# A change to a kernel

A Trainium2 kernel in raw Bass for eight cores. Each change is traced through the code before it is run; then its result is given, and at the end why.

## The inputs

From the reference program:

~~~python
kernel_name = 'mk_decoder_preln_d1_seqx_r4_973a48'
~~~

The reference program's inputs, by name, type and shape, before any split over the cores:

~~~text
x: float32 [8, 512, 256]
ctx_1024: float32 [8, 512, 256]
L0_attn_W_in: float32 [768, 256]
L0_attn_W_out: float32 [256, 256]
L0_attn_f_w1: float32 [2, 64, 1]
L0_attn_f_b1: float32 [2, 64]
L0_attn_f_w2: float32 [2, 256, 64]
L0_attn_f_b2: float32 [2, 256]
L0_xattn_ifgate_w: float32 [16, 768]
L0_xattn_ifgate_b: float32 [16]
L0_xattn_outnorm_w: float32 [256]
L0_ffn_W1: float32 [1024, 256]
L0_ffn_b1: float32 [1024]
L0_ffn_W2: float32 [256, 1024]
L0_ffn_b2: float32 [256]
~~~

## The kernel

This version passes the check below. Parts that the changes do not touch are left out, as marked.

~~~python
from contextlib import ExitStack
import numpy as np
from concourse import mybir
F32 = mybir.dt.float32
F32R = mybir.dt.float32r
BF16 = mybir.dt.bfloat16
ALU = mybir.AluOpType
ACT = mybir.ActivationFunctionType
AX_X = mybir.AxisListType.X
P = 128
CORES = 8
L, D = 512, 256
NT = L // P
KT = D // P
HALF = L // 2
ORDER, HID = 2, 64
NFFT = 2 * L
FJ = 4
WORKED = (1, 0, 2, 3)
MATS = 12
NS = 2 * FJ
FC = NS * P
LN_EPS = 1e-5
NH, DH = 8, 32
# ... lines 25 to 33 left out
FF = 1024
# ... lines 35 to 64 left out
def transform_tables():
    slot = np.arange(FJ * P)
    k = np.where(slot < P, 4 * slot, np.where(slot < HALF, 4 * (slot - P) + 2, 2 * (slot - HALF) + 1)).astype(np.float64)
    k_sin = k.copy()
    k_sin[0] = NFFT // 2
    n = np.arange(HALF) + 0.5
    waves = [np.cos(2 * np.pi / NFFT * np.outer(n, k)), np.sin(2 * np.pi / NFFT * np.outer(n, k_sin))]
    parts = [[(w[:P] + w[:P - 1:-1]) / 2, (w[:P] - w[:P - 1:-1]) / 2] for w in waves]
    mats = [(parts[cs][s], j) for j in range(FJ) for cs in range(2) for s in second_folds(j, cs)]
    fwd = np.stack([m[:, j * P:(j + 1) * P] for m, j in mats], axis=1)
    w = np.full(FJ * P, 2.0 / NFFT)
    w[0] = 1.0 / NFFT
    inv = np.stack([(m * w)[:, j * P:(j + 1) * P].T for m, j in mats], axis=1)
    m = np.arange(HALF)
    hc = np.cos(2 * np.pi / NFFT * np.outer(m, k))
    hs = np.sin(2 * np.pi / NFFT * np.outer(m, k))
    nyq = np.cos(np.pi * m)[:, None]
    sums = np.concatenate([hc[:, :HALF], hs[:, HALF:], nyq, 0 * nyq], axis=1)
    hs[:, 0] = 0.0
# ... lines 84 to 92 stand in the diff
    fwd, inv, sums, diffs, fsum = transform_tables()
    line = np.linspace(0.0, 1.0, L, dtype=np.float32)
    time = np.zeros((P, 11), np.float32)
    for i in range(2):
        m = np.arange(i * P, (i + 1) * P)
        time[:, 2 * i] = line[m]
        time[:, 2 * i + 1] = line[np.minimum(L - m, L - 1)]
    time[:, 4] = line[HALF]
    time[1:, 5], time[1:, 6] = 1.0, -1.0
    time[0, 7:11] = 1.0, -1.0, 1.0, 0.0
    s, t = np.arange(P)[:, None], np.arange(P)[None, :]
    mask = np.tile(np.where(s <= t, 0.0, NEG), (1, 2)).astype(np.float32)
    causal = (s <= t).astype(np.float32)
    head = np.arange(P)[:, None] // DH == np.arange(GV)[None, :] // V1
    heads = (head / np.sqrt(DH)).astype(np.float32)
    pick = np.zeros((P, NH, 2, P), np.float32)
# ... lines 109 to 113 left out
class Own:
    def __init__(self, eng, sem):
        self.eng, self.sem, self.n = eng, sem, 0
    def mark(self, ins):
        self.n += 1
        ins.then_inc(self.sem, 1)
    def then(self, ins):
        self.mark(ins)
        self.eng.wait_ge(self.sem, self.n)
def decoder_layer(nc, t_in, c_in, out):
    main = ExitStack()
    with main:
        def put(stack, name, shape, dt=F32):
            return stack.enter_context(nc.sbuf_tensor(name, shape, dt))
        def sb(name, shape, dt=F32):
            return put(main, name, shape, dt)
        def sem(name):
            return main.enter_context(nc.semaphore(name))
        bank = [main.enter_context(nc.psum_tensor(f"bank{i}", [P, 512], F32)) for i in range(8)]
# ... lines 133 to 135 left out
        rb = sb("rb", [P, NT, D])
        ob = sb("ob", [P, NT, D])
# ... lines 138 to 146 left out
        awake = sb("awake", [P, L], BF16)
        onesrow = sb("onesrow", [NH, L])
# ... lines 149 to 152 left out
        gb = sb("gb", [1, 2 * NH])
        gain = sb("gain", [P, D])
        gain1 = sb("gain1", [P, D])
        b1c = sb("b1c", [P, FT])
        b2c = sb("b2c", [P, D])
        w1n = sb("w1n", [P, KT * FF])
# ... lines 159 to 165 stand in the diff
        ctx = sb("ctx", [P, NT, D])
        k_t = sb("k_t", [P, KT, L])
        k_z = sb("k_z", [P, HT, KT, L])
        cv = sb("cv", [P, NT, NH, V1])
        mx2 = sb("mx2", [P, L], F32R)
        pick = sb("pick", [P, NH, 2, P], F32R)
        aw2 = sb("aw2", [P, 2, P], F32R)
        mask = sb("mask", [P, HALF], BF16)
# ... lines 174 to 181 stand in the diff
        xn_t = put(pa, "xn_t", [P, KT, L])
        xf = put(pa, "xf", [P, 2, KT, 2, P])
        xff = put(pa, "xff", [P, 2, KT, 2, P])
        vg = put(pa, "vg", [P, 2, 2, 2, D])
        vf2 = put(pa, "vf2", [P, 2, 2, D])
        g2 = put(pa, "g2", [P, KT, L])
        eo = put(pa, "eo", [P, 2, 2, D])
        minus = put(pa, "minus", [P, 2, D])
        ypm = vf2
        v2 = put(pa, "v2", [P, KT, L])
        pw = ExitStack()
        time = put(pw, "time", [P, 11])
        midway = put(pw, "midway", [P, 2])
# ... lines 195 to 197 left out
        sums = put(pw, "sums", [P, 2, L + 2])
        diffs = put(pw, "diffs", [P, 2, L])
# ... lines 200 to 229 left out
        pmat = put(pb, "pmat", [P, NH, L])
# ... lines 231 to 238 left out
        x3h = put(pc, "x3h", [P, KT, L], F32R)
        x3l = put(pc, "x3l", [P, KT, L], F32R)
        ff = put(pc, "ff", [P, 4, HALF])
        ffh = put(pc, "ffh", [P, 4, HALF], F32R)
        ffl = put(pc, "ffl", [P, 4, HALF], F32R)
        pc.close()
        own_v, own_p = sem("own_v"), sem("own_p")
        s_ldx = [sem(f"s_ldx{i}") for i in range(2)]
        s_ldf, s_ldsum, s_lddif, s_ldw2, s_win, s_fwd, s_inv, s_wout = (sem(n) for n in (
# ... lines 248 to 254 stand in the diff
            "s_midp", "s_mid", "s_fs", "s_fsa", "s_fsv", "s_filt", "s_filta"))
        s_var, s_rstd = sem("s_var"), sem("s_rstd")
        s_xn, s_tp, s_xt, s_xtv, s_xf = sem("s_xn"), sem("s_tp"), sem("s_xt"), sem("s_xtv"), sem("s_xf")
        s_vp, s_va, s_vv = sem("s_vp"), sem("s_va"), sem("s_vv")
        s_f, s_m, s_fu, s_specc, s_specs, s_first, s_b = (sem(n) for n in (
            "s_f", "s_m", "s_fu", "s_specc", "s_specs", "s_first", "s_b"))
        s_e1, s_e2 = sem("s_e1"), sem("s_e2")
        s_gm, s_gmp, s_vsum, s_v1 = sem("s_gm"), sem("s_gmp"), sem("s_vsum"), sem("s_v1")
        s_g2p, s_g2 = sem("s_g2p"), sem("s_g2")
        s_minus, s_eo, s_v2, s_v2p, s_op, s_res = (sem(n) for n in ("s_minus", "s_eo", "s_v2", "s_v2p", "s_op", "s_res"))
        s_gathered = sem("s_gathered")
        s_qs, s_qp, s_qr, s_qa, s_qc, s_quant = (sem(n) for n in ("s_qs", "s_qp", "s_qr", "s_qa", "s_qc", "s_quant"))
        s_qn, s_qtp, s_qt, s_qtv, s_gp, s_th = (sem(n) for n in ("s_qn", "s_qtp", "s_qt", "s_qtv", "s_gp", "s_th"))
        s_fabs, s_fexp, s_fln, s_gi, s_lsg, s_rowi, s_rowf = (sem(n) for n in (
            "s_fabs", "s_fexp", "s_fln", "s_gi", "s_lsg", "s_rowi", "s_rowf"))
        s_sc, s_sca, s_scv, s_scm, s_aw, s_awh, s_mx, s_ms, s_split, s_aw0 = (sem(n) for n in (
            "s_sc", "s_sca", "s_scv", "s_scm", "s_aw", "s_awh", "s_mx", "s_ms", "s_split", "s_aw0"))
        s_ek, s_ent, s_en, s_vs, s_st, s_bd, s_ip, s_in = (sem(n) for n in (
            "s_ek", "s_ent", "s_en", "s_vs", "s_st", "s_bd", "s_ip", "s_in"))
        s_dx, s_ed, s_pm, s_pmp, s_pv, s_num, s_numa, s_sq, s_ng = (sem(n) for n in (
            "s_dx", "s_ed", "s_pm", "s_pmp", "s_pv", "s_num", "s_numa", "s_sq", "s_ng"))
        s_rms, s_rln, s_rf, s_rb = sem("s_rms"), sem("s_rln"), sem("s_rf"), sem("s_rb")
        s_x3, s_xp, s_xh, s_xl, s_fp, s_fr, s_flp, s_fl, s_fo, s_ob = (sem(n) for n in (
# ... lines 278 to 291 left out
        def weighed(n):
            i, h = n // TWINS, 2 * (n % TWINS)
            two, hs = slice(i * HALF, (i + 1) * HALF), slice(h, h + 2)
            return pmat[:, hs, two], sc[:, hs, two], edec[:, hs]
        @block.sync
        def _(sp):
            sp.dma_start(fwb[:].rearrange("p a n -> p (a n)"), t_in["f_wb"].partition_broadcast(P)).then_inc(s_ldf, 16)
            sp.dma_start(time[:], c_in["time"]).then_inc(s_ldf, 16)
            sp.dma_start(sums[:], c_in["sums"]).then_inc(s_ldsum, 16)
            x = t_in["x"].rearrange("(i t p) d -> i p t d", i=2, p=P)
# ... lines 302 to 311 stand in the diff
            sp.dma_start(w1n[:].rearrange("p (k n) -> p k n", k=KT),
                         t_in["w1_t"].rearrange("(k p) n -> p k n", p=P)).then_inc(s_w1, 16)
            sp.dma_start(w2n[:].rearrange("p (f n) -> p f n", f=FT),
                         t_in["w2_t"].rearrange("(f p) n -> p f n", p=P)).then_inc(s_w2, 16)
            sp.dma_start(wout[:], t_in["w_out_t"].rearrange("(k p) n -> p k n", p=P)).then_inc(s_wout, 16)
            sp.dma_start(wg[:], t_in["gate_t"].rearrange("(k p) n -> p k n", p=P)).then_inc(s_gate, 16)
            sp.dma_start(gb[:], t_in["gate_b"].unsqueeze(0)).then_inc(s_gate, 16)
            sp.dma_start(k_t[:], t_in["ctx_t"].rearrange("(k p) t -> p k t", p=P)).then_inc(s_keys, 16)
            sp.wait_ge(s_kzero, 1)
            for j in range(HT):
                rows = slice(j * DH, (j + 1) * DH)
                sp.dma_start(k_z[rows, j], t_in["ctx_t"].rearrange("(k p) t -> p k t", p=P)[rows]).then_inc(s_keys, 16)
            sp.dma_start(ctx[:], t_in["ctx"].rearrange("(t p) d -> p t d", p=P)).then_inc(s_ctx, 16)
            sp.dma_start(causal[:], c_in["causal"]).then_inc(s_causal, 16)
            sp.dma_start(heads[:], c_in["heads"]).then_inc(s_late, 16)
            sp.dma_start(gain[:], t_in["norm_w"].partition_broadcast(P)).then_inc(s_late, 16)
            sp.dma_start(b2c[:], t_in["b2"].partition_broadcast(P)).then_inc(s_late, 16)
            sp.dma_start(b1c[:], t_in["b1"].rearrange("(f p) -> p f", p=P),
                         allow_slow_non_contiguous=True).then_inc(s_late, 16)
            for i, tiles in enumerate(RESULTS):
                sp.wait_ge(s_ob, i + 1)
                sp.dma_start(out.rearrange("(t p) d -> p t d", p=P)[:, tiles], ob[:, tiles]).then_inc(s_out, 16)
            sp.wait_ge(s_out, 16 * len(RESULTS))
# ... lines 335 to 341 stand in the diff
            own.then(pool.memset(half[:], -0.5))
            pool.memset(rounder[:], -ROUND)
            pool.memset(ones[:], 1.0)
            def inverse_root(n, i, two):
                pool.wait_ge(s_var, n)
# ... lines 347 to 350 left out
                    pool.wait_ge(s_b, g - 1)
                m = prod[:, g % 2]
                pool.tensor_tensor(spec[:, g % 2, 0], m[:, 0], m[:, 1], ALU.subtract).then_inc(s_specc, 1)
            inverse_root(1, 0, slice(0, 2))
            inverse_root(2, 0, slice(2, 4))
# ... lines 356 to 361 stand in the diff
            pool.tensor_tensor(wkv[:], wg[:, KT:2 * KT], wg[:, 2 * KT:3 * KT], ALU.add).then_inc(s_wkv, 1)
            pool.wait_ge(s_gm, 1)
            pool.tensor_tensor(gm[:, 2], eo[:, 0], vg[:, 1, 1], ALU.mult).then_inc(s_gmp, 1)
            pool.wait_ge(s_gmp, 1)
            pool.wait_ge(s_gm, 2)
            pool.tensor_tensor(eo[:, 0], gm[:, 0], gm[:, 1], ALU.add).then_inc(s_vsum, 1)
            pool.memset(cv[:, :, :, DH:V1], 1.0)
            for j in range(FJ):
                spectrum(FJ + j)
            pool.wait_ge(s_eo, 3)
            pool.wait_ge(s_g2, KT)
            n, to = conv_tokens(2), gated_tokens(2)
            own.then(pool.tensor_tensor(ypm[:, 1, :, n], eo[:, 0, :, n], eo[:, 1, :, n], ALU.subtract))
            pool.tensor_tensor(v2[:, :, to], ypm[:, 1, :, n], g2[:, :, to], ALU.mult).then_inc(s_v2p, 1)
            inverse_root(3, 1, slice(1, 3))
            inverse_root(4, 1, slice(0, NT, 3))
# ... lines 378 to 380 left out
            pool.tensor_scalar(gain1[:], gain[:], 1.0, None, ALU.add).then_inc(s_gain, 1)
            pool.wait_ge(s_gain, 1)
            def masked(h):
                pool.wait_ge(s_sca, SCALAR_SCORES.index(h) + 1)
                pool.tensor_tensor(sc[:, h].rearrange("p (c t) -> p c t", c=NT), sc[:, h].rearrange("p (c t) -> p c t", c=NT),
                                   causal[:].unsqueeze(1).to_broadcast([P, NT, P]), ALU.mult).then_inc(s_scm, 1)
# ... lines 387 to 396 left out
            pool.tensor_tensor(msum[:], lf[:], mx[:], ALU.add).then_inc(s_ms, 1)
            pool.wait_ge(s_en, 1)
            pool.wait_ge(s_ms, 1)
            def weighted(c):
                i0 = c * (c + 1) // 2
                w = en[:, i0:i0 + c + 1].unsqueeze(3).to_broadcast([P, c + 1, NH, V1])
                pool.tensor_tensor(vs[:, i0:i0 + c + 1], cv[:, 0:c + 1], w, ALU.mult).then_inc(s_vs, 1)
            def weigh_all(n0, n1):
                for n in range(n0, n1):
                    if n in POOL_DECAYS:
# ... lines 407 to 410 left out
                        pool.tensor_tensor(to, score, decay, ALU.mult).then_inc(s_pmp, 1)
# ... lines 412 to 415 left out
            pool.tensor_scalar(floor[:], en[:, PAIRS + NT - 1:NEN], DEN_EPS, None, ALU.add).then_inc(s_floor, 1)
            def gained(i):
# ... lines 418 to 420 left out
                two = slice(2 * i, 2 * i + 2)
                pool.tensor_tensor(ng[:, two], num[:, two, :, 0:DH], gain1[:].rearrange("p (h e) -> p h e", h=NH).unsqueeze(1)
                                   .to_broadcast([P, 2, NH, DH]), ALU.mult).then_inc(s_ng, 1)
            def residual_bias(i):
                two = slice(2 * i, 2 * i + 2)
                pool.tensor_tensor(rb[:, two], res3[:, two], b2c[:].unsqueeze(1).to_broadcast([P, 2, D]), ALU.add).then_inc(s_rb, 1)
            gained(0)
            weigh_all(7, 8)
            inverse_root(5, 2, slice(0, 2))
            gained(1)
            for n in range(POOL_FF):
                pool.wait_ge(s_fr, n + 1)
                pool.tensor_tensor(ffl[:, n % 4], ff[:, n % 4], ffh[:, n % 4].bitcast(F32), ALU.subtract).then_inc(s_flp, 1)
            inverse_root(6, 2, slice(2, 4))
            residual_bias(0)
# ... lines 436 to 441 stand in the diff
            act.wait_ge(s_feat, 2)
            act.activation(feat[:, 2:5], feat[:, 2:5], ACT.Silu).then_inc(s_silu, 1)
# ... lines 444 to 476 stand in the diff
            def second_differences(o):
                for pm in range(2):
                    act.wait_ge((s_b if pm else (s_e1, s_e2)[o]), (o + 1) * FJ if pm else 1)
                    if o == 0:
                        act.activation(minus[:, pm], bank[pm][:, D:2 * D], ACT.Copy).then_inc(s_minus, 1)
                    else:
                        act.activation(minus[:, pm].rearrange("p (k n) -> p k n", k=KT),
                                       bank[4 + pm][:].rearrange("p (k s n) -> p k s n", k=KT, s=2)[:, :, 1],
                                       ACT.Copy).then_inc(s_minus, 1)
            def first_slot(o):
                n = WORKED.index(0)
                g = o * FJ + n
# ... lines 489 to 500 stand in the diff
                act.activation(wn[:], wn[:], ACT.Copy, bias=ROUND, scale=qrec[:, i:i + 1]).then_inc(s_qa, 1)
            def take_off(i, wn, wq):
                act.wait_ge(s_qc, i + 1)
                act.activation(wq[:], wn[:], ACT.Identity, bias=rounder[:]).then_inc(s_quant, 1)
            scale_round(0, w1n)
            first_slot(1)
            second_differences(1)
            scale_round(1, w2n)
            take_off(0, w1n, w1q)
            for i, t in enumerate(UNFOLDED):
                act.wait_ge(s_gathered, i + 1)
                act.activation(res2[:, t], bank[PROJECTED_BANKS[i]][:, 0:D], ACT.Copy).then_inc(s_res, 1)
            for i in range(2):
                act.wait_ge(s_qtp, 2 * i + 1)
                act.activation(q_t[:, 0, i * HALF:(i + 1) * HALF], bank[(6, 4)[i]][:, i * HALF:(i + 1) * HALF], ACT.Copy).then_inc(s_qt, 1)
            act.wait_ge(s_gp, 1)
            act.activation(th[:], bank[3][:, 0:NT * 2 * NH].rearrange("p (c n) -> p c n", c=NT), ACT.Tanh, scale=1.0 / CAP).then_inc(s_th, 1)
            act.preload_act_table_set("natural_log_exp_and_others")
            act.wait_ge(s_fabs, 1)
            act.activation(fexp[:], fabs[:], ACT.Exp, scale=-1.0).then_inc(s_fexp, 1)
            act.wait_ge(s_fexp, 1)
            act.activation(fln[:], fexp[:], ACT.Ln, bias=ones[:, 0:1]).then_inc(s_fln, 1)
            def scores(h):
                act.wait_ge(s_sc, h + 1)
                act.activation(sc[:, h], bank[SCORE_BANKS[h % HT]][:], ACT.Copy, scale=float(DH) ** -0.5).then_inc(s_sca, 1)
            scores(2)
            act.wait_ge(s_aw, 1)
            for c in range(2):
                act.activation(aw2[2 * DH * c:2 * DH * c + NH],
                               aw[:].rearrange("h (i c s) -> h i c s", i=2, c=2)[:, :, c], ACT.Copy).then_inc(s_awh, 1)
# ... lines 531 to 534 left out
            for c in range(NT - 1):
                i0 = c * (c + 1) // 2
                last = act.activation(ek[:, i0:i0 + c + 1].rearrange("h c s -> h (c s)"), aw[:, 0:(c + 1) * P], ACT.Exp,
                                      bias=nmx[:, c:c + 1])
# ... lines 539 to 548 left out
            act.activation(en[:, 0:PAIRS], bank[2][:, 0:PAIRS * NH].rearrange("p (n r) -> p n r", r=NH), ACT.Copy).then_inc(s_en, 1)
            decays(2)
            decays(3)
            for c in range(1, NT):
                act.activation(ek[:, PAIRS + c - 1], mx[:, c * P:(c + 1) * P], ACT.Exp, scale=-1.0,
                               bias=mx[:, c * P - 1:c * P])
            act.wait_ge(s_ms, 1)
            act.activation(ek[:, PAIRS + NT - 1:NEN].rearrange("h c s -> h (c s)"), msum[:], ACT.Exp,
                           scale=-1.0).then_inc(s_ek, 1)
# ... lines 558 to 563 left out
            act.activation(num[:, 0], bank[4][:, 0:HV].rearrange("p (h e) -> p h e", h=NH), ACT.Copy).then_inc(s_numa, 1)
            act.wait_ge(s_numa, 1)
            squares(0, slice(0, 1)).then_inc(s_sq, 1)
            act.wait_ge(s_ent, 2)
            act.activation(en[:, PAIRS:NEN], bank[2][:, PAIRS * NH:NEN * NH].rearrange("p (n r) -> p n r", r=NH),
                           ACT.Copy).then_inc(s_en, 1)
            decays(5)
            def guess(i):
# ... lines 572 to 575 left out
                act.activation(tiny[:, 6, two], tiny[:, 5, two], ACT.Exp, scale=-0.5).then_inc(s_rf, 1)
            squares(1, slice(1, 2)).then_inc(s_sq, 1)
# ... lines 578 to 580 left out
            def upper(i):
                two = slice(i * HALF, (i + 1) * HALF)
                for k in range(KT):
                    act.wait_ge(s_xp, 2 * i + k + 1)
                    act.activation(x3h[:, k, two], bank[X3_BANKS[i][k]][:, two], ACT.Copy).then_inc(s_xh, 1)
# ... lines 586 to 588 left out
            squares(3, slice(3, 4)).then_inc(s_sq, 1)
            act.wait_ge(s_late, 64)
            for n in range(FF_STEPS):
# ... lines 592 to 600 left out
                act.activation(ff[:, n % 4], bank[b][:, 0:HALF], ACT.Relu, bias=b1c[:, f:f + 1]).then_inc(s_fr, 1)
        @block.tensor
        def _(pe):
            def stay_awake(n, where):
                for _ in range(n):
                    pe.matmul(bank[where][:], awake[:, 0:P], awake[:], start=True, stop=True)
            pe.wait_ge(s_awake, 1)
            stay_awake(10, 7)
            pe.wait_ge(s_ldsum, 16)
            for i in range(2):
                pe.wait_ge(s_fold, i + 1)
                last = pe.matmul(bank[0][:], fold[:, 0, i], sums[:, i, 0:L], start=(i == 0), stop=(i == 1))
            last.then_inc(s_fs, 1)
            pe.matmul(bank[2][:, 0:2], feat[:, 4], time[:, 7:9], start=True, stop=True).then_inc(s_midp, 1)
            pe.wait_ge(s_lddif, 16)
            for i in range(2):
                pe.matmul(bank[1][:], fold[:, 1, i], diffs[:, i], start=(i == 0), stop=False, skip_group_check=True)
            nyquist = bank[1][:, HALF:HALF + 2]
# ... lines 619 to 628 stand in the diff
                pe.wait_ge(s_xn, t + 1)
                for k in range(KT):
                    last = pe.transpose(bank[3 + k][:, t * P:(t + 1) * P], xn[:, t, k * P:(k + 1) * P], ident[:])
# ... lines 632 to 654 stand in the diff
                    pe.wait_ge(s_fu, g - 1)
                for cs in (1, 0) if o else (0, 1):
                    if o and n == 0:
                        pe.wait_ge(s_v1, 2 - part(j, cs))
                    folds = second_folds(j, cs)
                    for i, u in enumerate(folds):
# ... lines 661 to 663 left out
            def part(j, cs):
                return cs if j < FJ // 2 else 1 - cs
            def backward1(n):
                j = WORKED[n]
                if j == 0:
                    pe.wait_ge(s_first, 1)
                for cs in range(2) if j < FJ // 2 else (1, 0):
                    pe.wait_ge(s_specs if cs else s_specc, n + 1)
                    for i, u in enumerate(second_folds(j, cs)):
                        last = pe.matmul(bank[part(j, cs)][:, u * D:(u + 1) * D], inv[:, matrix(j, cs) + i],
                                         spec[:, n % 2, cs], start=(n == 0), stop=(n == FJ - 1),
                                         skip_group_check=True)
                    if n == FJ - 1 and part(j, cs) == 0:
                        last.then_inc(s_e1, 1)
                last.then_inc(s_b, 1)
            def backward2(n):
# ... lines 680 to 682 left out
                for cs in range(2) if j < FJ // 2 else (1, 0):
                    pe.wait_ge(s_specs if cs else s_specc, FJ + n + 1)
                    folds, m = second_folds(j, cs), matrix(j, cs)
                    for k in range(KT):
                        last = pe.matmul(bank[4 + part(j, cs)][:, k * HALF + folds[0] * P:k * HALF + (folds[-1] + 1) * P],
                                         spec[:, n % 2, cs, k * P:(k + 1) * P],
                                         inv[:, m:m + len(folds)].rearrange("p s a -> p (s a)"),
                                         start=(n == 0 and k == 0), stop=(n == FJ - 1), skip_group_check=True)
                    if n == FJ - 1 and part(j, cs) == 0:
                        last.then_inc(s_e2, 1)
                last.then_inc(s_b, 1)
            def gate2(k):
                for c in range(KT):
                    last = pe.matmul(bank[2 + k][:], win[:, c, 2 * D + k * P:2 * D + (k + 1) * P], xn_t[:, c],
                                     start=(c == 0), stop=(c == KT - 1))
                last.then_inc(s_g2p, 1)
            def magnitude(i, where):
                pe.wait_ge(s_qs, i + 1)
                pe.matmul(bank[where][:, 0:2], ones[:], qsum[:, i:i + 1].to_broadcast([P, 2]), start=True, stop=True).then_inc(s_qp, 1)
            pe.wait_ge(s_va, 2)
            pe.wait_ge(s_vv, 2)
# ... lines 704 to 729 stand in the diff
                    last = pe.matmul(bank[3][:, c * 2 * NH:(c + 1) * 2 * NH], src[:, k, c * P:(c + 1) * P], w[:, k],
# ... lines 731 to 737 stand in the diff
            pe.matmul(bank[3][:, 0:NT * 2 * NH], onesrow[0:1, 0:P], gb[0:1].unsqueeze(1).to_broadcast([1, NT, 2 * NH]),
                      start=True, stop=False, skip_group_check=True)
            gates(False, 0)
            forward(1, 0)
# ... lines 742 to 750 stand in the diff
                backward2(j)
            pe.wait_ge(s_wout, 16)
            pe.wait_ge(s_qr, 2)
            pe.wait_ge(s_fu, 2 * FJ)
            for i, t in enumerate(UNFOLDED):
                pe.matmul(bank[PROJECTED_BANKS[i]][:, 0:D], ident[:], res[:, t], start=True, stop=False)
            for i, t in enumerate(UNFOLDED):
                if t == 2:
                    pe.wait_ge(s_v2p, 1)
                else:
                    pe.wait_ge(s_v2, 1 + sum(u != 2 for u in UNFOLDED[:i]))
# ... lines 762 to 766 left out
            for i, t in enumerate(UNFOLDED):
# ... lines 768 to 789 left out
            def rows(src, where):
# ... lines 791 to 797 left out
            rows(gi, 6).then_inc(s_rowi, 1)
            scores(2)
            pe.wait_ge(s_lsg, 1)
            rows(lsg, 2).then_inc(s_rowf, 1)
# ... lines 802 to 934 left out
        def _(dve):
            own = Own(dve, own_v)
            dve.memset(awake[:], 0.0).then_inc(s_awake, 1)
# ... lines 938 to 950 left out
            def variances(i, tiles):
                dve.tensor_scalar(var[:, i, tiles], mv[:, i, tiles, 1], LN_EPS, None, ALU.add).then_inc(s_var, 1)
# ... lines 953 to 959 left out
            def normalise(n, i, src, dst, done, two):
                dve.wait_ge(s_rstd, n)
                for t in range(NT)[two]:
                    dve.tensor_scalar(dst[:, t], src[:, t], mv[:, i, t, 0:1], rstd[:, i, t:t + 1],
                                      ALU.subtract, ALU.mult).then_inc(done, 1)
            dve.wait_ge(s_silu, 1)
            dve.scalar_tensor_tensor(fold[:, 0, 0], feat[:, 1], time[:, 5:6], feat[:, 0], ALU.mult, ALU.add)
            dve.scalar_tensor_tensor(fold[:, 1, 0], feat[:, 1], time[:, 6:7], feat[:, 0], ALU.mult, ALU.add).then_inc(s_fold, 1)
            dve.wait_ge(s_silu, 2)
            dve.tensor_tensor(fold[:, 0, 1], feat[:, 2], feat[:, 3], ALU.add)
            dve.tensor_tensor(fold[:, 1, 1], feat[:, 2], feat[:, 3], ALU.subtract).then_inc(s_fold, 1)
            for i in range(2):
                dve.wait_ge(s_ldx[i], 16)
# ... lines 973 to 984 stand in the diff
            dve.wait_ge(s_xt, 1)
            for pm, op in enumerate((ALU.add, ALU.subtract)):
                dve.tensor_tensor(xf[:, pm, :, 0], xn_t[:, :, 0:P], xn_t[:, :, L - 1:L - 1 - P:-1], op)
                dve.tensor_tensor(xf[:, pm, :, 1], xn_t[:, :, HALF - 1:P - 1:-1], xn_t[:, :, HALF:HALF + P], op).then_inc(s_xf, 1)
# ... lines 989 to 1017 stand in the diff
                both = bank[6 + g % 2][:].rearrange("p (a d) -> p a d", a=2)
                m = prod[:, g % 2]
                dve.tensor_tensor(m[:, 0:2], both, filt[:, o, j:j + FJ + 1:FJ], ALU.mult).then_inc(s_m, 1)
                dve.tensor_tensor(m[:, 2], xs, filt[:, o, j], ALU.mult)
                dve.tensor_tensor(m[:, 3], xc, filt[:, o, FJ + j], ALU.mult).then_inc(s_fu, 1)
# ... lines 1023 to 1025 left out
                dve.tensor_tensor(spec[:, g % 2, 1], m[:, 2], m[:, 3], ALU.add).then_inc(s_specs, 1)
            def scale(i, where):
                dve.wait_ge(s_qp, i + 1)
                own.then(dve.tensor_scalar(qden[:, i:i + 1], bank[where][:, 0:1], 1.0 / (FF * D), Q_EPS, ALU.mult, ALU.add))
                dve.reciprocal(qrec[:, i:i + 1], qden[:, i:i + 1]).then_inc(s_qr, 1)
            def clip(i, wn):
                dve.wait_ge(s_qa, i + 1)
                dve.tensor_scalar(wn[:], wn[:], ROUND + 1.0, ROUND - 1.0, ALU.min, ALU.max).then_inc(s_qc, 1)
            def unfold(plus, minus, near, far):
                own.mark(dve.tensor_tensor(near, plus, minus, ALU.add))
                own.then(dve.tensor_tensor(far, plus, minus, ALU.subtract))
            def unfold_tokens(pm):
                dve.wait_ge(s_minus, pm + 1)
                unfold(bank[pm][:, 0:D], minus[:, pm], eo[:, pm, 0], eo[:, pm, 1])
            def unfold_channels(pm, far):
                n = slice(HALF - 1, P - 1, -1) if far else slice(0, P)
                dve.tensor_tensor(eo[:, pm, :, n], bank[4 + pm][:].rearrange("p (k s n) -> p k s n", k=KT, s=2)[:, :, 0],
                                  minus[:, pm].rearrange("p (k n) -> p k n", k=KT),
                                  ALU.subtract if far else ALU.add).then_inc(s_eo, 1)
            def joined(t):
                n = conv_tokens(t)
                own.mark(dve.tensor_tensor(ypm[:, t // 2, :, n], eo[:, 0, :, n], eo[:, 1, :, n], ALU.add if t < 2 else ALU.subtract))
            def gated(t):
                n, to = conv_tokens(t), gated_tokens(t)
                dve.tensor_tensor(v2[:, :, to], ypm[:, t // 2, :, n], g2[:, :, to], ALU.mult).then_inc(s_v2, 1)
# ... lines 1051 to 1065 stand in the diff
            dve.tensor_tensor(gm[:, 1], eo[:, 1], vg[:, 1, 1], ALU.mult).then_inc(s_gm, 1)
            own.then(dve.tensor_tensor(gm[:, 3], eo[:, 1], vg[:, 0, 1], ALU.mult))
            dve.wait_ge(s_gmp, 1)
            own.then(dve.tensor_tensor(eo[:, 1], gm[:, 2], gm[:, 3], ALU.add))
            fold_again(1)
# ... lines 1071 to 1076 stand in the diff
            scale(1, 2)
            clip(0, w1n)
            dve.wait_ge(s_minus, 3)
            unfold_channels(0, True)
            unfold_channels(0, False)
            dve.wait_ge(s_minus, 4)
            dve.wait_ge(s_g2, KT)
# ... lines 1084 to 1115 left out
            for i in range(2):
                dve.wait_ge(s_qtp, 2 * i + 2)
                dve.tensor_copy(q_t[:, 1, i * HALF:(i + 1) * HALF], bank[(7, 5)[i]][:, i * HALF:(i + 1) * HALF]).then_inc(s_qtv, 1)
            clip(1, w2n)
            def scores(h):
                dve.wait_ge(s_sc, h + 1)
                dve.scalar_tensor_tensor(sc[:, h].rearrange("p (c t) -> p c t", c=NT),
                                         bank[SCORE_BANKS[h % HT]][:].rearrange("p (c t) -> p c t", c=NT), float(DH) ** -0.5,
                                         causal[:].unsqueeze(1).to_broadcast([P, NT, P]), ALU.mult, ALU.mult).then_inc(s_scv, 1)
# ... lines 1125 to 1128 left out
            dve.scalar_tensor_tensor(fabs[:], fone[:], -1.0, fone[:], ALU.mult, ALU.max).then_inc(s_fabs, 1)
            dve.tensor_scalar(gi[:], th[:, :, 0:NH], CAP, None, ALU.mult).then_inc(s_gi, 1)
# ... lines 1131 to 1137 left out
            dve.tensor_tensor(lsg[:], fmin[:], fone[:], ALU.add).then_inc(s_lsg, 1)
# ... lines 1139 to 1146 left out
            dve.tensor_scalar(nmx[:], mx[:, P - 1::P], -1.0, None, ALU.mult).then_inc(s_mx, 1)
# ... lines 1148 to 1153 left out
            def own_heads(i):
                cs = (slice(0, 1), slice(1, 3))[i]
                for k in range(KT):
                    dve.wait_ge(s_st, KT * i + k + 1)
                    dve.tensor_tensor(bd[:, k, cs], bank[k][:, cs.start * GV:cs.stop * GV].rearrange("p (c e) -> p c e", e=GV),
                                      heads[:].unsqueeze(1).to_broadcast([P, cs.stop - cs.start, GV]), ALU.mult).then_inc(s_bd, 1)
            def from_states(i):
                cs = (slice(0, 1), slice(1, 3))[i]
                for k in range(KT):
# ... lines 1163 to 1165 left out
                    dve.tensor_tensor(inter[:, cs, hs], bank[k][:, cs.start * GV:cs.stop * GV].rearrange(
                        "p (c h e) -> p c h e", h=HT, e=V1), w, ALU.mult).then_inc(s_in, 1)
                dve.wait_ge(s_in, KT * (i + 1))
            def numerators(c):
                dve.wait_ge(s_pv, c + 1)
                dve.tensor_tensor(num[:, c], bank[(4, 5, 6, 2)[c]][:, 0:HV].rearrange("p (h e) -> p h e", h=NH),
                                  inter[:, c - 1], ALU.add).then_inc(s_num, 1)
# ... lines 1173 to 1178 left out
            def mean_squares(i, two):
# ... lines 1180 to 1182 left out
                dve.scalar_tensor_tensor(v[:, two], ms[:, two], 1.0 / DH, d2[:, two], ALU.mult, ALU.add).then_inc(s_rms, 1)
# ... lines 1184 to 1203 left out
            def result(tiles):
# ... lines 1205 to 1208 left out
                dve.tensor_tensor(ob[:, tiles], rb[:, tiles], bank[4 + i][:, n].rearrange("p (t d) -> p t d", d=D),
                                  ALU.add).then_inc(s_ob, 1)
            low, high = slice(0, 2), slice(2, 4)
            def weigh_all(n0, n1):
                for n in range(n0, n1):
                    if n not in POOL_DECAYS:
# ... lines 1215 to 1218 left out
                        dve.scalar_tensor_tensor(to, decay, BOUND, score, ALU.min, ALU.mult).then_inc(s_pm, 1)
# ... lines 1220 to 1260 left out
def kernel(x, ctx_1024, L0_attn_W_in, L0_attn_W_out, L0_attn_f_w1, L0_attn_f_b1, L0_attn_f_w2, L0_attn_f_b2,
# ... lines 1262 to 1268 left out
    f_w2b = np.stack([np.concatenate([w2[0], b2[0], rest]), np.concatenate([b2[1], rest, w2[1]])])
# ... lines 1270 to 1277 left out
    dram = lambda name, a, kind="ExternalInput": nc.dram_tensor(name, a.shape, mybir.dt.from_np(a.dtype), kind=kind).ap()
    t_in = {n: dram(f"in_{n}_dram", a) for n, a in per_core[0].items()}
    c_in = {n: dram(f"table_{n}_dram", a) for n, a in consts.items()}
# ... lines 1281 to 1286 left out
~~~

## The check

Each version is built for the chip and then run in the instruction-level simulator with its race detector on. The run must end, and the outputs must be finite and agree with the reference within bounds. A version can fail by a data race, a semaphore race, a deadlock, NaN or inf, wrong values, a read of memory that it has not written, or a refusal by the build. The simulator fills memory that was never written with NaN and refuses most reads of bytes that still belong to an earlier tile.

## Change 1, to the kernel above

~~~diff
--- before.py
+++ after.py
@@ -84,9 +84,8 @@
     diffs = np.concatenate([hc[:, HALF:], hs[:, :HALF]], axis=1)
     tile = lambda a: a.reshape(HALF // P, P, -1).transpose(1, 0, 2)
     t = np.arange(L)
-    full_c, full_s = np.cos(2 * np.pi / NFFT * np.outer(t, k)).sum(0), np.sin(2 * np.pi / NFFT * np.outer(t, k)).sum(0)
-    full_s[0] = np.cos(np.pi * t).sum()
-    fsum = np.concatenate([full_c, full_s])[None]
+    full_s = np.sin(2 * np.pi / NFFT * np.outer(t, k)).sum(0)
+    fsum = full_s[HALF:].reshape(2, P).T
     f = lambda a: np.ascontiguousarray(a, dtype=np.float32)
     return f(fwd), f(inv), f(tile(sums)), f(tile(diffs)), f(fsum)
 def tables():
@@ -159,7 +158,6 @@
         w2n = sb("w2n", [P, FT * D])
         w1q = sb("w1q", [P, KT * FF], F32R)
         w2q = sb("w2q", [P, FT * D], F32R)
-        qpart = sb("qpart", [P, 2, 4])
         qsum = sb("qsum", [P, 2])
         qden = sb("qden", [P, 2])
         qrec = sb("qrec", [P, 2])
@@ -174,8 +172,11 @@
         causal = sb("causal", [P, P])
         heads = sb("heads", [P, GV])
         pa = ExitStack()
-        fspec = put(pa, "fspec", [P, ORDER, FC])
-        fw2 = put(pa, "fw2", [P, ORDER, D])
+        fspec = put(pa, "fspec", [P, FC])
+        fw2 = put(pa, "fw2", [P, D])
+        fb2 = put(pa, "fb2", [P, ORDER, D])
+        fb0 = put(pa, "fb0", [1, ORDER, D])
+        fsum = put(pa, "fsum", [P, 2])
         filt = put(pa, "filt", [P, ORDER, NS, D])
         fwd = put(pa, "fwd", [P, MATS, P])
         inv = put(pa, "inv", [P, MATS, P])
@@ -248,7 +249,8 @@
             "s_ldf", "s_ldsum", "s_lddif", "s_ldw2", "s_win", "s_fwd", "s_inv", "s_wout"))
         s_ctx, s_keys, s_gate, s_w1, s_w2, s_late, s_causal, s_cast, s_out = (sem(n) for n in (
             "s_ctx", "s_keys", "s_gate", "s_w1", "s_w2", "s_late", "s_causal", "s_cast", "s_out"))
-        s_awake, s_ident, s_rows0, s_kzero = (sem(n) for n in ("s_awake", "s_ident", "s_rows0", "s_kzero"))
+        s_awake, s_ident, s_kzero = (sem(n) for n in ("s_awake", "s_ident", "s_kzero"))
+        s_ldb2, s_ldfs, s_fb0, s_fixed, s_biased = (sem(n) for n in ("s_ldb2", "s_ldfs", "s_fb0", "s_fixed", "s_biased"))
         s_wkv, s_gain, s_floor = sem("s_wkv"), sem("s_gain"), sem("s_floor")
         s_feat, s_silu, s_fold = sem("s_feat"), sem("s_silu"), sem("s_fold")
         s_midp, s_mid, s_fs, s_fsa, s_fsv, s_filt, s_filta = (sem(n) for n in (
@@ -302,10 +304,9 @@
             for i in range(2):
                 sp.dma_start(res[:, 2 * i:2 * i + 2], x[i]).then_inc(s_ldx[i], 16)
             sp.dma_start(diffs[:], c_in["diffs"]).then_inc(s_lddif, 16)
-            sp.dma_start(fw2[:], t_in["f_w2b"].rearrange("o p d -> p o d")).then_inc(s_ldw2, 16)
-            sp.wait_ge(s_rows0, 1)
-            sp.dma_start(fspec[HID:HID + 1, 0], c_in["fsum"]).then_inc(s_ldw2, 16)
-            sp.dma_start(fspec[0:1, 1], c_in["fsum"]).then_inc(s_ldw2, 16)
+            for o in range(ORDER):
+                rows = slice(o * HID, (o + 1) * HID)
+                sp.dma_start(fw2[rows], t_in["f_w2b"][o, rows]).then_inc(s_ldw2, 16)
             sp.dma_start(win[:], t_in["w_in_t"].rearrange("(k p) n -> p k n", p=P)).then_inc(s_win, 16)
             sp.dma_start(fwd[:], c_in["fwd"]).then_inc(s_fwd, 16)
             sp.dma_start(inv[:], c_in["inv"]).then_inc(s_inv, 16)
@@ -335,7 +336,6 @@
         @block.gpsimd
         def _(pool):
             own = Own(pool, own_p)
-            pool.memset(fspec[:], 0.0).then_inc(s_rows0, 1)
             own.then(pool.memset(ident[:], 0.0))
             pool.affine_select(out=ident[:], in_=ident[:], compare_op=ALU.not_equal, fill=1.0, base=0,
                                pattern=[[-1, P]], channel_multiplier=1).then_inc(s_ident, 1)
@@ -356,6 +356,11 @@
             pool.memset(k_z[:], 0.0).then_inc(s_kzero, 1)
             pool.dma_start(pick[:], c_in["pick"]).then_inc(s_cast, 16)
             pool.dma_start(mask[:], c_in["mask"]).then_inc(s_cast, 16)
+            pool.wait_ge(s_ldb2, 32)
+            pool.tensor_scalar(fb0[:], fb2[0:1], float(L), None, ALU.mult).then_inc(s_fb0, 1)
+            pool.wait_ge(s_fb0, 1)
+            pool.wait_ge(s_filta, ORDER)
+            pool.tensor_tensor(filt[0:1, :, 0], filt[0:1, :, 0], fb0[:], ALU.add).then_inc(s_fixed, 1)
             for j in range(FJ):
                 spectrum(j)
             pool.wait_ge(s_gate, 32)
@@ -436,6 +441,9 @@
             residual_bias(1)
         @block.scalar
         def _(act):
+            for o in range(ORDER):
+                act.dma_start(fb2[:, o], t_in["f_w2b"][o, HID - o * HID].partition_broadcast(P)).then_inc(s_ldb2, 16)
+            act.dma_start(fsum[:], c_in["fsum"]).then_inc(s_ldfs, 16)
             act.preload_act_table_set("silu_and_others")
             act.wait_ge(s_feat, 1)
             act.activation(feat[:, 0:2], feat[:, 0:2], ACT.Silu).then_inc(s_silu, 1)
@@ -444,33 +452,31 @@
             act.wait_ge(s_midp, 1)
             act.activation(midway[:], bank[2][:, 0:2], ACT.Copy).then_inc(s_mid, 1)
             act.wait_ge(s_fs, 1)
-            act.wait_ge(s_rows0, 1)
             act.wait_ge(s_mid, 1)
             sines = 3 * HALF
-            for o in range(ORDER):
-                rows = slice(o * HID, (o + 1) * HID)
-                plus, minus_ = midway[rows, 0:1], midway[rows, 1:2]
-                act.activation(fspec[rows, o, 0:P], bank[0][rows, 0:P], ACT.Identity, bias=plus)
-                act.activation(fspec[rows, o, P:HALF], bank[0][rows, P:HALF], ACT.Identity, bias=minus_)
-                act.activation(fspec[rows, o, sines:FC:2], bank[0][rows, HALF:L:2], ACT.Identity, bias=plus)
-                act.activation(fspec[rows, o, sines + 1:FC:2], bank[0][rows, HALF + 1:L:2], ACT.Identity,
-                               bias=minus_).then_inc(s_fsa, 1)
+            plus, minus_ = midway[:, 0:1], midway[:, 1:2]
+            act.activation(fspec[:, 0:P], bank[0][:, 0:P], ACT.Identity, bias=plus)
+            act.activation(fspec[:, P:HALF], bank[0][:, P:HALF], ACT.Identity, bias=minus_)
+            act.activation(fspec[:, sines:FC:2], bank[0][:, HALF:L:2], ACT.Identity, bias=plus)
+            act.activation(fspec[:, sines + 1:FC:2], bank[0][:, HALF + 1:L:2], ACT.Identity, bias=minus_).then_inc(s_fsa, 1)
             act.wait_ge(s_tp, 1)
             act.activation(xn_t[:, 0], bank[3][:], ACT.Copy).then_inc(s_xt, 1)
-            def filter_copy(o, i, where):
-                act.wait_ge(s_filt, NS // 2 * o + i + 1)
-                act.activation(filt[:, o, 2 * i:2 * i + 2], bank[where][:].rearrange("p (n d) -> p n d", d=D),
-                               ACT.Copy).then_inc(s_filta, 1)
+            def filter_copy(i, n, banks):
+                act.wait_ge(s_filt, n)
+                for o, where in enumerate(banks):
+                    act.activation(filt[:, o, 2 * i:2 * i + 2], bank[where][:].rearrange("p (n d) -> p n d", d=D),
+                                   ACT.Copy).then_inc(s_filta, 1)
+            def magnitudes(i, wn):
+                act.wait_ge((s_w1, s_w2)[i], 16)
+                act.activation((ob, rb)[i][:].rearrange("p t d -> p (t d)").bitcast(BF16), wn[:], ACT.Abs, accum_out=qsum[:, i:i + 1]).then_inc(s_qs, 1)
             def values_gate(i, where):
                 act.wait_ge(s_vp, i + 1)
                 act.activation(vg[:, i // 2, 1], bank[where][:].rearrange("p (a d) -> p a d", a=2),
                                ACT.Copy).then_inc(s_va, 1)
-            filter_copy(0, 0, 5)
-            filter_copy(0, 1, 6)
+            filter_copy(0, 1, (5, 6))
             values_gate(0, 0)
             values_gate(2, 2)
-            filter_copy(0, 2, 7)
-            filter_copy(0, 3, 4)
+            filter_copy(2, 2, (4, 5))
             def gate_copy(k):
                 act.wait_ge(s_g2p, k + 1)
                 act.activation(g2[:, k], bank[2 + k][:], ACT.Copy).then_inc(s_g2, 1)
@@ -489,12 +495,12 @@
                 act.wait_ge(s_specc, g + 1)
                 act.wait_ge(s_specs, g + 1)
                 act.activation(spec[0:1, n % 2], prod[0:1, n % 2, 0:2], ACT.Copy).then_inc(s_first, 1)
+            first_slot(0)
+            magnitudes(0, w1n)
+            second_differences(0)
             gate_copy(0)
-            first_slot(0)
-            second_differences(0)
             gate_copy(1)
-            for i, where in enumerate((5, 4, 3, 2)):
-                filter_copy(1, i, where)
+            magnitudes(1, w2n)
             act.activation(identb[:], ident[:], ACT.Copy)
             def scale_round(i, wn):
                 act.wait_ge(s_qr, i + 1)
@@ -619,10 +625,12 @@
             for i in range(2):
                 pe.matmul(nyquist, fold[:, 0, i], sums[:, i, L:L + 2], start=False, stop=False, skip_group_check=True)
             pe.matmul(nyquist, feat[:, 4], time[:, 9:11], start=False, stop=True, skip_group_check=True).then_inc(s_fs, 1)
-            def filters(o, i, where):
+            def filters(i, banks):
                 for n in range(2 * i, 2 * i + 2):
-                    last = pe.matmul(bank[where][:, (n % 2) * D:(n % 2 + 1) * D], fspec[:, o, n * P:(n + 1) * P], fw2[:, o],
-                                     start=True, stop=True)
+                    for o, where in enumerate(banks):
+                        rows = slice(o * HID, (o + 1) * HID)
+                        last = pe.matmul(bank[where][:, (n % 2) * D:(n % 2 + 1) * D], fspec[rows, n * P:(n + 1) * P], fw2[rows],
+                                         start=True, stop=True, tile_position=(rows.start, 0))
                 last.then_inc(s_filt, 1)
             pe.wait_ge(s_ident, 1)
             for t in range(NT):
@@ -632,23 +640,21 @@
                     if t == NT - 1:
                         last.then_inc(s_tp, 1)
             pe.wait_ge(s_fsa, 1)
-            pe.wait_ge(s_ldw2, 48)
-            filters(0, 0, 5)
-            pe.wait_ge(s_fsv, 1)
-            filters(0, 1, 6)
+            pe.wait_ge(s_ldw2, 32)
+            filters(0, (5, 6))
             pe.wait_ge(s_win, 16)
             for i in range(4):
                 pm, gate = i // 2, i % 2 == 0
                 pe.wait_ge(s_xf, i + 1)
                 if i == 1:
-                    pe.wait_ge(s_fsv, ORDER)
+                    pe.wait_ge(s_fsv, 1)
                 for u in range(2):
                     for k in range(KT):
                         last = pe.matmul(bank[i][:, u * D:(u + 1) * D], (xf if gate else xff)[:, pm, k, u],
                                          win[:, k, D:2 * D] if gate else win[:, k, 0:D], start=(k == 0), stop=(k == KT - 1))
                 last.then_inc(s_vp, 1)
-            filters(0, 2, 7)
-            filters(0, 3, 4)
+            pe.wait_ge(s_filta, 1)
+            filters(2, (4, 5))
             def forward(o, n):
                 g, j = o * FJ + n, WORKED[n]
                 if g >= 2:
@@ -704,26 +710,21 @@
             pe.wait_ge(s_filta, 2)
             pe.wait_ge(s_fwd, 16)
             forward(0, 0)
-            pe.wait_ge(s_filta, 3)
             forward(0, 1)
-            gate2(0)
+            filters(1, (2, 3))
+            pe.wait_ge(s_filta, 4)
+            filters(3, (4, 5))
             pe.wait_ge(s_inv, 16)
             backward1(0)
             forward(0, 2)
             backward1(1)
             forward(0, 3)
             backward1(2)
-            pe.wait_ge(s_filta, 4)
+            backward1(3)
+            pe.wait_ge(s_biased, 2 * ORDER)
+            gate2(0)
+            gate2(1)
             magnitude(0, 4)
-            pe.wait_ge(s_fsa, ORDER)
-            filters(1, 0, 5)
-            backward1(3)
-            gate2(1)
-            pe.wait_ge(s_qr, 1)
-            filters(1, 1, 4)
-            pe.wait_ge(s_g2, 2)
-            filters(1, 2, 3)
-            filters(1, 3, 2)
             def gates(q, c):
                 src, w = (q_t, wg) if q else (k_t, wkv)
                 for k in range(KT):
@@ -731,7 +732,7 @@
                                      start=False, stop=(q and k == KT - 1),
                                      skip_group_check=True)
                 return last
-            pe.wait_ge(s_filta, 7)
+            pe.wait_ge(s_g2, KT)
             pe.wait_ge(s_wkv, 1)
             pe.wait_ge(s_keys, 16 * (1 + HT))
             pe.wait_ge(s_gate, 32)
@@ -742,9 +743,9 @@
             forward(1, 1)
             for c in range(1, NT):
                 gates(False, c)
-            pe.wait_ge(s_filta, 8)
             magnitude(1, 2)
             forward(1, 2)
+            pe.wait_ge(s_qr, 1)
             backward2(0)
             forward(1, 3)
             for j in range(1, FJ):
@@ -973,12 +974,8 @@
                 token_stats(0, res, slice(2 * i, 2 * i + 2))
             for i in range(2):
                 normalise(1 + i, 0, res, xn, s_xn, slice(2 * i, 2 * i + 2))
-            dve.wait_ge(s_rows0, 1)
             dve.wait_ge(s_fs, 2)
-            def spectrum_copy(o):
-                rows = slice(o * HID, (o + 1) * HID)
-                dve.tensor_copy(fspec[rows, o, HALF:3 * HALF], bank[1][rows, :]).then_inc(s_fsv, 1)
-            spectrum_copy(0)
+            dve.tensor_copy(fspec[:, HALF:3 * HALF], bank[1][:]).then_inc(s_fsv, 1)
             dve.wait_ge(s_tp, 2)
             dve.tensor_copy(xn_t[:, 1], bank[4][:]).then_inc(s_xtv, 1)
             dve.wait_ge(s_xtv, 1)
@@ -989,29 +986,36 @@
                 dve.wait_ge(s_xf, 2 * pm + 1)
                 dve.tensor_tensor(xff[:, pm, :, 0], xf[:, pm, :, 0], xf[:, pm, :, 1], ALU.add)
                 dve.tensor_tensor(xff[:, pm, :, 1], xf[:, pm, :, 0], xf[:, pm, :, 1], ALU.subtract).then_inc(s_xf, 1)
-                if pm == 0:
-                    spectrum_copy(1)
-            def magnitudes(i, wn, q0, q1):
-                dve.wait_ge((s_w1, s_w2)[i], 16)
-                for q in range(q0, q1):
-                    last = dve.tensor_reduce(qpart[:, i, q:q + 1], wn[:, q * 512:(q + 1) * 512], AX_X, ALU.add,
-                                             apply_absolute_value=True)
-                own.then(last)
-                if q1 == 4:
-                    dve.tensor_reduce(qsum[:, i:i + 1], qpart[:, i], AX_X, ALU.add).then_inc(s_qs, 1)
             def values_copy(i):
                 dve.wait_ge(s_vp, i + 1)
                 dve.tensor_copy(vg[:, i // 2, 0], bank[i][:].rearrange("p (a d) -> p a d", a=2)).then_inc(s_vv, 1)
             values_copy(1)
-            magnitudes(0, w1n, 0, 3)
             values_copy(3)
+            def biased_cosines():
+                dve.wait_ge(s_ldb2, 16 * ORDER)
+                dve.wait_ge(s_filt, 3)
+                for o in range(ORDER):
+                    dve.tensor_tensor(filt[:, o, 2:4], bank[2 + o][:].rearrange("p (n d) -> p n d", d=D),
+                                      fb2[:, o:o + 1].to_broadcast([P, 2, D]), ALU.add).then_inc(s_biased, 1)
+            def biased_sines():
+                dve.wait_ge(s_ldfs, 16)
+                dve.wait_ge(s_filt, 4)
+                for o in range(ORDER):
+                    for n in range(2):
+                        last = dve.scalar_tensor_tensor(filt[:, o, FJ + 2 + n], fb2[:, o], fsum[:, n:n + 1],
+                                                        bank[4 + o][:, n * D:(n + 1) * D], ALU.mult, ALU.add)
+                    last.then_inc(s_biased, 1)
             def products(o, n):
                 g, j = o * FJ + n, WORKED[n]
                 dve.wait_ge(s_f, g + 1)
                 if g >= 2:
                     dve.wait_ge(s_specc, g - 1)
-                if n == 0:
-                    dve.wait_ge(s_filta, NS // 2 * (o + 1))
+                if o == 0 and n == 0:
+                    dve.wait_ge(s_filta, 2 * ORDER)
+                if o == 0 and j == 0:
+                    dve.wait_ge(s_fixed, 1)
+                if o == 0 and n == FJ // 2:
+                    dve.wait_ge(s_biased, 2 * ORDER)
                 if n >= 2 and WORKED[n - 2] == 0:
                     dve.wait_ge(s_first, o + 1)
                 xc, xs = bank[6 + g % 2][:, 0:D], bank[6 + g % 2][:, D:2 * D]
@@ -1051,15 +1055,12 @@
             def fold_again(pm):
                 dve.tensor_tensor(vf2[:, pm, 0], eo[:, pm, 0], eo[:, pm, 1], ALU.add)
                 dve.tensor_tensor(vf2[:, pm, 1], eo[:, pm, 0], eo[:, pm, 1], ALU.subtract).then_inc(s_v1, 1)
-            magnitudes(0, w1n, 3, 4)
             products(0, 0)
             products(0, 1)
-            magnitudes(1, w2n, 0, 2)
+            biased_cosines()
+            biased_sines()
             products(0, 2)
-            magnitudes(1, w2n, 2, 3)
             products(0, 3)
-            magnitudes(1, w2n, 3, 4)
-            scale(0, 4)
             unfold_tokens(0)
             dve.tensor_tensor(gm[:, 0], eo[:, 0], vg[:, 0, 1], ALU.mult).then_inc(s_gm, 1)
             unfold_tokens(1)
@@ -1071,6 +1072,7 @@
             dve.wait_ge(s_vsum, 1)
             fold_again(0)
             products(1, 0)
+            scale(0, 4)
             products(1, 1)
             products(1, 2)
             products(1, 3)
~~~

### Trace

1. Hunks in order.
 - Tables: `fsum` shrinks to the sine sums of slots 256..511, laid out [128, 2].
 - `qpart` goes. `fspec` becomes [P, 1024] and `fw2` [P, 256]. `fb2`, `fb0` and `fsum` are new in `pa`.
 - `s_rows0` goes; `s_ldb2, s_ldfs, s_fb0, s_fixed, s_biased` come.
 - Sync: `fw2` loads in two row halves (`s_ldw2` 32).
 - Pool: the `fspec` memset goes; a fix of `filt[0:1, :, 0]` is added.
 - ACT: three DMAs, full-partition `fspec` writes, a new `filter_copy`, `magnitudes` through `ob`/`rb`, and `gate_copy` moved.
 - PE: 64-row filter matmuls with `tile_position`, banks (5,6), (4,5), (2,3), (4,5), and moved `gate2` and `magnitude`.
 - DVE: one spectrum copy, biased evacuations of banks 2..5, and `scale(0, 4)` after `products(1, 0)`.

2. Is the closed form of the bias right? The old rows multiplied b2 by the sum over t = 0..511 of cos and sin. For even nonzero k the angle covers whole cycles, so both sums are 0. For k = 0 the cosine sum is 512 = L. For odd k the sum of exponentials is 2/(1 - e^{iθ}), whose real part is 1 and whose imaginary part is nonzero. The Nyquist column, `cos(np.pi * t).sum()`, is 0. Odd k fills slots 256..511, which are cosine blocks 2, 3 and sine blocks 6, 7. The new code adds `fb2` to `filt[:, o, 2:4]`, `fb2 * fsum` to `filt[:, o, FJ + 2 + n]`, and `L * b2` to partition 0 of block 0. `full_s[HALF:].reshape(2, P).T` puts slot 256 + n*128 + p at [p, n]. All terms agree.

3. Are the right weight rows taken? `f_w2b` order 0 is [w2[0], b2[0], rest] and order 1 is [b2[1], rest, w2[1]]. Rows 0:64 of order 0 and 64:128 of order 1 are the two w2 matrices. `HID - o * HID` gives 64 and 0, the two b2 rows. `fb2` has one full writer per order, and both its readers wait for 32.

4. Is `fspec` wholly written without the memset? ACT writes 0:128, 128:256, and both parities of 768:1024. DVE writes 256:768. Together that is 0:1024 over all 128 partitions. `filters(0)` reads 0:256 after `s_fsa` 1, which sits on ACT's last write. `filters(2)` (512:768) and `filters(1)` (256:512) come after PE has waited `s_fsv` 1. `filters(3)` reads 768:1024, covered by `s_fsa`. Every printed wait on `s_rows0` is removed: Sync, ACT and DVE.

5. Are the 64-row matmuls legal? Both operands start at partition 0 or 64, and `tile_position=(rows.start, 0)` matches; the output starts at partition 0. Two row tiles must not write one bank together, says the Trainium skill's PSUM page. With `filters(0)`, o = 0 goes to bank 5 and o = 1 to bank 6, and n = 1 repeats that pairing. In `filters(2)` bank 5 belongs to the other row tile, but full-array matmuls and `pe.wait_ge(s_filta, 1)` lie between. `filters(1)` uses 2/3 and `filters(3)` uses 4/5, the same pairing as `filters(2)`. Each half-bank is a single start/stop group, so cleared bits lose nothing.

6. Bank reuse.
 - Bank 5 before `filters(2)`: the copy of o = 0 raises `s_filta` to 1.
 - Bank 4 there: `xn_t[:, 1]` was copied before `s_xf`, which PE waited for.
 - Bank 1 for i = 1: `s_fsv` 1. Bank 0 for i = 0: `s_fsa` 1 follows all its readers.
 - Banks 2, 3 for `filters(1)`: `s_va` 2 and `s_vv` 2. Bank 6 for `forward(0, 0)`: `s_filta` 2.
 - Banks 4, 5 for `filters(3)`: `s_filta` 4.
 - `gate2` into 2 and 3, and `magnitude(0, 4)`: `s_biased` 4, after all four DVE reads.
 - `gates` in bank 3 and `magnitude(1, 2)`: `s_g2` 2.
 - `backward2(0)` into bank 4: `s_qr` 1, after `scale(0, 4)` has read it.

7. Counts on `s_filt`: PE issues 0, 2, 1, 3, giving 1, 2, 3, 4. ACT waits 1 for blocks 0:2 and 2 for blocks 4:6. DVE waits 3 for banks 2/3 and 4 for banks 4/5. The increment is on the last matmul, and the TensorE page states that matmuls end in program order.

8. Does each product see finished filters? `products(0, 0)` has j = 1, blocks 1 and 5, and waits `s_filta` 4. `products(0, 1)` has j = 0, blocks 0 and 4, and waits `s_fixed`. `products(0, 2)` and later have `s_biased` 4. Order 1 comes after all of these on DVE. Pool's fix waits `s_filta` 2, so both block-0 copies are done, and it touches only partition 0 of block 0, disjoint from block 1, which DVE may be reading. `fb0` is waited through `s_fb0`.

9. Is there a cycle? PE: forward(0,0), forward(0,1), filters(1), `s_filta` 4, filters(3), backward1(0). ACT gets `s_filta` to 4 needing only `s_filt` 2 and `s_vp`. DVE reaches `biased_cosines` after products 0 and 1, which need forwards 0 and 1 and Pool's fix; the fix needs only `s_filta` 2 and the loads. `products(0, 3)` waits `s_first` 1; ACT's `first_slot(0)` needs spectra 0 and 1 only. `backward1(1)` needs the same.

10. The later part. ACT then runs `magnitudes(0)`, `second_differences(0)` (needs `s_b` 4, from `backward1(3)`), then `gate_copy(0)`; PE issues `gate2` after `backward1(3)`. PE's `magnitude(0, 4)` needs `s_qs` 1, already ahead of the gates on ACT. `forward(1, 2)` needs `s_fu` 5, from `products(1, 0)`. `scale(0, 4)` follows that product and releases `s_qr` 1 before `backward2(0)`. `magnitude(1, 2)` needs ACT's `magnitudes(1)`, which follows `gate_copy(1)` and needs only `s_w2`. No loop closes.

11. Is the `magnitudes` operand sound? `ob` and `rb` hold 1024 fp32, so 2048 bf16, equal to `w1n` and `w2n` at 2048 each. The accumulator is fp32 in `qsum`; the Trainium skill's ScalarE tables page says the accumulator adds the fp32 results, so the bf16 junk output does not degrade the sum. `rb` and `ob` get real data from Pool and DVE far downstream of `s_qs`, through `s_qp` and `s_qr`. Abs is in the `silu_and_others` set that ACT has preloaded. `scale_round` overwrites `wn` later on the same engine, after `s_qr`. Summation order changes only in the last bits.

12. Other operands: `scalar_tensor_tensor` has one PSUM input (bank 4 + o) and SBUF scalars; Pool touches SBUF only. Space in `pa` changes by -4096 - 1024 + 2048 + 2048 + 8 bytes, a fall. The overlay tensors move relative to `pa`; their declarations are partly left out, but the printed first writes of the later phases come after the projection.

13. Weighing: no fault stands. The riskiest new access is Pool's in-place add on `filt[0:1, :, 0]` against ACT's copy and DVE's product, closed by `pool.wait_ge(s_filta, ORDER)` and `dve.wait_ge(s_fixed, 1)`. Residual doubt lies in the row-tiled fp32 matmul, the size-changing bitcast, and the unseen overlay lines. The forecast is a pass.

Verdict before the run: it passes the check (chance of passing: 84 in 100).

### Result

The version passed the check. It also gave the right result on a Trainium2 chip.

## Why change 1 passed

A near version failed with a data race:

~~~text
PsumBankConflict: PSUM bank conflict (core 0): PE WRITE(bank4) and the earlier DVE READ(bank4) both use PSUM bank 4, partitions 0-31, and nothing orders them: the earlier instruction is DVE instruction #78 and engine PE is only synchronized with DVE instructions through #76.
Prior Instruction I-1157 : DVE TensorScalarPtr wait:S[s_qp]>=1 out=[dt.float32@qden_set:[[2, 128], [1, 1]]] in=[dt.float32@bank4_set:[[512, 128], [1, 1]], 0.000003814697265625, 0.00001] op0=AluOpType.mult reverse0=False op1=AluOpType.add reverse1=False apply_transpose=False is_tensor_scalar_addr=False is_scalar_tensor_tensor=False is_tensor_tensor_scan=False negate_second_output=False  update:S[own_v]++1
[cut]
~~~

From that version to this one:

~~~diff
--- before.py
+++ after.py
@@ -746,4 +746,5 @@
             magnitude(1, 2)
             forward(1, 2)
+            pe.wait_ge(s_qr, 1)
             backward2(0)
             forward(1, 3)
~~~

The fragile place is bank 4 between `scale(0, 4)` and `backward2(0)`. `magnitude(0, 4)` writes the bank. DVE's `scale` reads it with `bank[where][:, 0:1]` and then raises `s_qr` through the reciprocal. The change moves `scale(0, 4)` to after `products(1, 0)`, and it takes away the old `pe.wait_ge(s_qr, 1)` that stood before `filters(1, 1, 4)`.

Before `backward2(0)`, PE's other waits reach only the DVE work up to `products(1, 0)`: `forward(1, 2)` is led by `pe.wait_ge(s_fu, g - 1)`, with g = 6, so a count of 5. The `scale` read comes later in DVE's queue. The `s_qr` 2 wait stands after all of `backward2`.

In this version `pe.wait_ge(s_qr, 1)` stands directly before `backward2(0)`. The reciprocal waits for the `own` count of the `scale` read, so `s_qr` 1 implies that the read of bank 4 is complete.

The near version lacks only that line. Its message names a PE write of bank 4 against DVE instruction #78, whose printed form waits `S[s_qp]>=1` and reads `bank4_set`: the `scale(0, 4)` read. PE was synchronised only through #76. The deciding rule is the PSUM page's: two engines on one bank and quadrant must be ordered by a semaphore. The message applies it.

The trace in hindsight. The forecast was right. Step 6 decided it: "`backward2(0)` into bank 4: `s_qr` 1, after `scale(0, 4)` has read it" names the exact pair that the near version's run reports. Step 10 shows that the same wait closes no cycle. One count in step 6 is wrong but harmless: DVE reads banks 2 to 5 six times, two in `biased_cosines` and four in `biased_sines`, while the four are the increments of `s_biased`; the last increment still follows the last read. Step 12 rested on overlay declarations that are partly left out. The result settles, for the build and the simulator, the doubts about the row-tiled fp32 matmul, the size-changing bitcast and the overlay; the chip run gave right values.

To carry over. When a PSUM read is moved later in its engine's queue, or a wait between that read and the bank's next writer is removed, check that a remaining wait before the next write implies that the read is complete, for example by counting an increment on the read itself or on a later compute instruction of its engine (not on a trailing nop), and not merely one from an earlier instruction of the same engine.
